# A change to a kernel

A Trainium2 kernel in raw Bass. Each change is traced through the code before it is run; then its result is given, and at the end why.

## The inputs

From the reference program:

~~~python
kernel_name = 'mk_prb_d2_jaxref_r8_3b51f5'
~~~

The reference program's inputs, by name, type and shape:

~~~text
L0_attn_x: float32 [1, 2048, 128]
L0_attn_gamma: float32 [128]
L0_attn_w_q: float32 [128, 1024]
L0_attn_w_kv: float32 [128, 2048]
L0_attn_null_kv: float32 [16, 4, 64]
L0_attn_q_scale: float32 [64]
L0_attn_k_scale: float32 [64]
L0_attn_w_out: float32 [1024, 128]
L0_ffn_ln_g: float32 [128]
L0_ffn_ln_b: float32 [128]
L0_ffn_Wr: float32 [128, 7]
L0_ffn_W1: float32 [7, 128, 512]
L0_ffn_W3: float32 [7, 128, 512]
L0_ffn_W2: float32 [7, 512, 128]
L0_ffn_W1s: float32 [128, 512]
L0_ffn_W3s: float32 [128, 512]
L0_ffn_W2s: float32 [512, 128]
L1_attn_W_q: float32 [128, 128]
L1_attn_b_q: float32 [128]
L1_attn_W_k: float32 [128, 128]
L1_attn_b_k: float32 [128]
L1_attn_W_v: float32 [128, 128]
L1_attn_b_v: float32 [128]
L1_attn_W_o: float32 [128, 128]
L1_attn_b_o: float32 [128]
L1_ffn_Wg: float32 [128, 8]
L1_ffn_W1: float32 [8, 128, 512]
L1_ffn_b1: float32 [8, 512]
L1_ffn_W2: float32 [8, 512, 128]
L1_ffn_b2: float32 [8, 128]
~~~

## The kernel

This version passes the check below. Parts that the changes do not touch are left out, as marked.

~~~python
from contextlib import ExitStack
import numpy as np
import concourse.bass as bass
from concourse import mybir
ALU = mybir.AluOpType
ACT = mybir.ActivationFunctionType
# ... lines 7 to 12 stand in the diff
T = 2048
NT = T // P
QW = 512
NQB = T // QW
TPQ = QW // P
EPS = 1e-5
BIG = 1e30
E = 8
F = 512
# ... lines 22 to 27 stand in the diff
NULLS = 2
KW = NULLS + T
# ... lines 30 to 40 left out
def chain(eng, sem):
    count = [0]
    def link(ins):
        count[0] += 1
        ins.then_inc(sem, 1)
        eng.wait_ge(sem, count[0])
# ... lines 47 to 50 left out
def chunks0():
    out = []
    for qt in range(NT):
        end, at, n = NULLS + P * (qt + 1), 0, 0
# ... lines 55 to 91 left out
def prepare(nc, mem, layer, dram):
    routed = E - 1 if layer == 0 else E
    capacity = CAP0 if layer == 0 else CAP1
    with ExitStack() as ctx:
        def sb(name, shape, dt=F32):
            return ctx.enter_context(nc.sbuf_tensor(f"{name}_{layer}", shape, dt))
        def sem(name):
            return ctx.enter_context(nc.semaphore(f"{name}_{layer}"))
        xn = sb("xn", [P, NT, D])
        cen = sb("cen", [P, NT, D])
# ... lines 102 to 108 stand in the diff
        soft = sb("soft", [P, NT, E])
        eq = sb("eq", [P, NT, E])
        cand = sb("cand", [P, NT, E])
        mask = sb("mask", [P, 2, NT, E])
        maskb = sb("maskb", [P, 2, NT, E], BF16)
# ... lines 114 to 120 stand in the diff
        ps_log = ctx.enter_context(nc.psum_tensor(f"ps_log_{layer}", [P, NT, 32], F32))
        ps_cnt = ctx.enter_context(nc.psum_tensor(f"ps_cnt_{layer}", [P, 2 * NT * E], F32))
        ps_tot = ctx.enter_context(nc.psum_tensor(f"ps_tot_{layer}", [P, 2 * NT * E], F32))
        x_loaded = sem("x_loaded")
        consts_loaded = sem("consts_loaded")
        step = sem("step")
# ... lines 127 to 138 left out
        if layer == 0:
# ... lines 140 to 142 left out
            nk_hi = sb("nk_hi", [DH0, 2 * H0], F16)
            nk_lo = sb("nk_lo", [DH0, 2 * H0], F16)
# ... lines 145 to 151 stand in the diff
            b_o = sb("b_o", [P, D])
            gates_ready = sem("gates_ready")
            gates_turned = sem("gates_turned")
            bias_ready = sem("bias_ready")
        block = ctx.enter_context(nc.Block())
        @block.sync
        def _(sp):
            if layer == 0:
                sp.dma_start(mem.acc[:, :, :], dram["x"].rearrange("(t p) d -> p t d", p=P)).then_inc(x_loaded, 16)
                sp.dma_start(mem.ident[:, :], dram["ident"]).then_inc(consts_loaded, 16)
                sp.dma_start(mem.mask_q[:, :], dram["mask_q"]).then_inc(consts_loaded, 16)
                sp.dma_start(mem.mask_k[:, :], dram["mask_k"]).then_inc(consts_loaded, 16)
                sp.dma_start(mem.lower[:, :], dram["lower"]).then_inc(consts_loaded, 16)
                sp.dma_start(vecs[:, :], dram["vecs"]).then_inc(consts_loaded, 16)
                sp.dma_start(nk[:, :], dram["null_k"]).then_inc(consts_loaded, 16)
                sp.dma_start(mem.scales[:, :], dram["scales"]).then_inc(consts_loaded, 16)
            else:
# ... lines 169 to 176 stand in the diff
            link(dve.memset(ones_row[:, :], 1.0))
            if layer == 0:
                link(dve.memset(mem.minus_half[:, :], -0.5))
            if layer == 0:
# ... lines 181 to 183 left out
                layer_norm(link, dve, xn[:, :, :], mem.y[:, :, :], cen[:, :, :], sq[:, :, :], col,
                           lambda ins: ins.then_inc(normed, 1), var_ready, rstd_ready, 2)
# ... lines 186 to 261 left out
            for e in range(E):
                link(dve.tensor_tensor_scan(before[:, :, e], ones_row[:, :], total[:, :, e], 0.0, ALU.mult, ALU.add))
            link(dve.tensor_tensor(before[:, :, :], before[:, :, :], total[:, :, :], ALU.subtract))
            pos_t = pos[:, :, :, :].rearrange("p k t e -> p (k t) e")
            mask_t = mask[:, :, :, :].rearrange("p k t e -> p (k t) e")
            link(dve.tensor_tensor(pos_t, before[:, :, :], ps_cnt[:, :].rearrange("p (t e) -> p t e", e=E), ALU.add))
# ... lines 268 to 282 stand in the diff
                                       b_o[:, :].unsqueeze(1).to_broadcast([P, NT, D]), ALU.add))
                for n in range(NQB):
                    dve.wait_ge(bias_ready, n + 1)
                    acc = mem.acc[:, TPQ * n:TPQ * n + TPQ, :].rearrange("p t d -> p (t d)")
# ... lines 287 to 292 stand in the diff
            if layer == 0:
                pool.wait_ge(var_ready, 3)
                pool.tensor_tensor(nkcol[:, 1:2], nkcol[:, 0:1], mem.minus_half[0:2 * H0, 0:1], ALU.pow).then_inc(rstd_ready, 1)
        @block.scalar
        def _(act):
            if layer == 0:
                act.wait_ge(consts_loaded, loads)
            for n in range(NQB):
                cols = slice(QW * n, QW * n + QW)
                act.wait_ge(tiles_turned, TPQ * n + TPQ)
                if layer == 0:
                    act.activation(mem.yaT[:, cols], turned[n][:, :], ACT.Copy, scale=vecs[:, 0:1]).then_inc(act_read, 1)
            act.wait_ge(diff_ready, 1)
            act.activation(small[:, 7, :], small[:, 6, :], ACT.Exp).then_inc(exp_ready, 1)
            if layer == 1:
                act.activation(soft[:, :, :], soft[:, :, :], ACT.Exp).then_inc(exp_ready, 1)
            else:
                act.activation(soft[:, 0, :], small[:, 6, 0:E], ACT.Copy).then_inc(exp_ready, 1)
        @block.tensor
        def _(pe):
# ... lines 313 to 315 left out
            for t in range(NT):
                at = P * (t % TPQ)
# ... lines 318 to 327 left out
            chosen = maskb[:, :, :, :].rearrange("p k t e -> p (k t e)")
            pe.matmul(ps_cnt[:, :], mem.lower_b[:, :], chosen, start=True, stop=True).then_inc(counted, 1)
            pe.matmul(ps_tot[:, :], mem.ones_b[:, :], chosen, start=True, stop=True).then_inc(counted, 1)
            if layer == 1:
                pe.wait_ge(gates_ready, 1)
                pe.transpose(ps_cnt[:, 0:P], gates_flat[:, :], mem.ident[:, :]).then_inc(gates_turned, 1)
                pe.wait_ge(gates_ready, 2)
# ... lines 335 to 340 stand in the diff
            return ctx.enter_context(nc.sbuf_tensor(f"f_{name}_{layer}", shape, dt))
        def sem(name):
            return ctx.enter_context(nc.semaphore(f"f_{name}_{layer}"))
# ... lines 344 to 349 stand in the diff
            w3 = [sb(f"w3{k}", [P, F]) for k in range(2)]
            act_out = sb("act_out", [P, 2, QW])
# ... lines 352 to 373 stand in the diff
                sp.dma_start(w1[k][:, :], flat(d_w1[bass.ds(e, 1), :, :])).then_inc(loaded[k], 16)
                sp.dma_start(w2[k][:, :, :].rearrange("p c d -> p (c d)"), flat(d_w2[bass.ds(e, 1), :, :])).then_inc(loaded[k], 16)
                if gated:
# ... lines 377 to 460 stand in the diff
PROJ_AT = spread(range(NT), SLOT_HEAD, 23, NB0)
TRANS_AT = spread(range(2 * NQB), 28, TURN_AT, NB0)
# ... lines 463 to 466 left out
NPROB = 8
# ... lines 468 to 482 left out
def done_by(kind, n, more, first, x=None):
    done = 0
    for part in range(2):
        for units in misc_units(part, more, first):
            for unit in units:
                done += 1
                if unit == (kind, n) and x in (None, part):
                    return done
def before_step(i, first):
    return MISC_FIRST if first else i * MISC_PER + (MISC_FIRST - 2)
AFTER_LAST = before_step(PAIRS, False) - PROJECT - 1
# ... lines 494 to 500 stand in the diff
        def sem(name):
            return ctx.enter_context(nc.semaphore(f"a0_{name}"))
        def banks(name, n):
            return [ctx.enter_context(nc.psum_tensor(f"a0_{name}{k}", [P, QW], F32)) for k in range(n)]
# ... lines 505 to 530 left out
        out_t = sb("out_t", [P, T])
        maxima = sb("maxima", [P, NT, MAXCH])
        max_all = sb("max_all", [P, NT])
# ... lines 534 to 543 stand in the diff
        rows_loaded = sem("rows_loaded")
# ... lines 545 to 564 left out
        added = sem("added")
        block = ctx.enter_context(nc.Block())
# ... lines 567 to 628 left out
            def transpose(c, bank):
                at = P * (c // NQB)
                for j in range(TPQ):
                    mm = pe.transpose(ps_misc[bank][:, P * j:P * j + P], raw[:, TPQ * (c % NQB) + j, at:at + P],
                                      mem.ident[:, :])
                mm.then_inc(misc_full, 1)
# ... lines 635 to 837 left out
        def _(pool):
# ... lines 839 to 864 left out
            def step(i, more, first=False):
                base = before_step(i, first)
                for x, b, _, _, _ in steps(more, first):
                    if b > 0:
                        add(i, x, b, base, more, first)
                    if x == 0 and more:
                        if b in POWER_AT:
                            power(i + 1, POWER_AT[b])
            link = chain(pool, zeroed)
            link(pool.memset(ones_col[:, :], 1.0))
            for x in range(2):
                link(pool.memset(q_rest[x][DH0:P, :], 0.0))
                link(pool.memset(q_max[x][DH0:P, :], 0.0))
# ... lines 878 to 883 stand in the diff
            step(PAIRS - 1, False)
        @block.vector
        def _(dve):
            def unit(kind, n, full, bank, pairs, turns):
# ... lines 888 to 893 left out
                elif kind == "trans":
                    cols = slice(QW * (n % NQB), QW * (n % NQB) + QW)
# ... lines 896 to 904 left out
                elif kind == "den":
                    at = TPQ * n[1]
                    dve.reciprocal(rden[:, at:at + TPQ], ps[:, 0:TPQ]).then_inc(misc_done, 1)
                elif kind == "out":
                    dve.wait_ge(misc_done, full - 1)
                    for j in range(TPQ):
                        t = TPQ * n[1] + j
                        ins = dve.scalar_tensor_tensor(out=mem.acc[:, t, :], in0=ps[:, P * j:P * j + P],
# ... lines 913 to 937 left out
            def step(i, more, first=False):
                base = before_step(i, first)
                done = 0
# ... lines 941 to 962 left out
            for c in range(2 * NQB):
                unit("trans", c, NT + c + 1, (NT + c) % 2, None, None)
            dve.wait_ge(head_loaded[0], 16 * HEAD_LOADS)
            for c in range(NC0):
                chunk(c, c + 1)
            finish_max(0, NC0, 0)
            unit("turn", 0, PROJECT + 1, PROJECT % 2, None, None)
            step(0, True, first=True)
            with dve.Fori(1, PAIRS - 1) as i:
                step(i, True)
# ... lines 973 to 978 stand in the diff
TURN_AT1 = 17
SCALE1 = float(1 / np.sqrt(np.float32(DH1)))
# ... lines 981 to 1000 left out
def project1(nc, mem, dram, parts, values_all):
    with ExitStack() as ctx:
        def sb(name, shape, dt=F32):
            return ctx.enter_context(nc.sbuf_tensor(f"p1_{name}", shape, dt))
        def sem(name):
            return ctx.enter_context(nc.semaphore(f"p1_{name}"))
        w = sb("w", [P, 3 * P])
        bias = sb("bias", [P, 3 * P])
# ... lines 1009 to 1014 left out
        turned = sb("turned", [P, NT, P])
        part = sb("part", [P, 2, PARTS, NT, P], BF16)
        part_t = sb("part_t", [P, 2, T], BF16)
        ps = [ctx.enter_context(nc.psum_tensor(f"p1_ps{k}", [P, QW], F32)) for k in range(2)]
        ps_t = [ctx.enter_context(nc.psum_tensor(f"p1_pt{k}", [P, 2 * QW], BF16)) for k in range(4)]
        loaded = sem("loaded")
        projected = sem("projected")
        step = sem("step")
        raw_ready = sem("raw_ready")
        v_step = sem("v_step")
        parts_ready = sem("parts_ready")
# ... lines 1026 to 1031 stand in the diff
            sp.dma_start(w[:, :], dram["w_qkv1"]).then_inc(loaded, 16)
            sp.dma_start(bias[:, :], dram["b_qkv1"].to_broadcast([P, 3 * P])).then_inc(loaded, 16)
            sp.dma_start(rope[:, :, :, :].rearrange("p c t f -> p (c t f)"), dram["rope"]).then_inc(loaded, 16)
            for n in range(2 * PARTS):
                sp.wait_ge(turned_read, 2 * n + 2)
                sp.dma_start(parts[n // PARTS, n % PARTS, :, :], part_t[:, n % 2, :]).then_inc(stored[n % 2], 16)
            for k in range(2):
                sp.wait_ge(stored[k], 16 * PARTS)
        @block.tensor
        def _(pe):
            pe.wait_ge(loaded, 48)
# ... lines 1043 to 1047 left out
            for n in range(2 * PARTS):
                pe.wait_ge(parts_ready, n + 1)
                for half in range(2):
# ... lines 1051 to 1053 left out
                    for j in range(NT // 2):
                        mm = pe.transpose(ps_t[u % 4][:, P * j:P * j + P],
# ... lines 1056 to 1058 left out
        def _(act):
            for n in range(2 * PARTS):
                for half in range(2):
                    u = 2 * n + half
                    act.wait_ge(turned_full, u + 1)
                    if n >= 2:
                        act.wait_ge(stored[n % 2], 16 * (n // 2))
                    act.copy(part_t[:, n % 2, 2 * QW * half:2 * QW * (half + 1)], ps_t[u % 4][:, :]).then_inc(turned_read, 1)
        @block.gpsimd
        def _(pool):
            pool.memset(values_all[:, :, :, :, :], 1.0).then_inc(v_step, 1)
            pool.wait_ge(v_step, 1)
            pool.wait_ge(raw_ready, NT)
            for a in range(2):
# ... lines 1073 to 1078 stand in the diff
            for t in range(NT):
                dve.wait_ge(projected, t + 1)
                dve.tensor_tensor(raw[:, t, :], ps[t % 2][:, 0:3 * P], bias[:, :], ALU.add).then_inc(raw_ready, 1)
            dve.wait_ge(raw_ready, NT)
            cos, sin = rope[:, 0, :, :], rope[:, 1, :, :]
            for k in range(2):
                even, odd = raw[:, :, P * k:P * k + 64], raw[:, :, P * k + 64:P * k + P]
# ... lines 1086 to 1094 left out
                for n in range(PARTS):
                    ins = dve.tensor_copy(part[:, k, n, :, :], turned[:, :, :])
                    ins.then_inc(parts_ready, 1)
                    dve.wait_ge(parts_ready, PARTS * k + n + 1)
                    if n < PARTS - 1:
                        link(dve.tensor_tensor(turned[:, :, :], turned[:, :, :], part[:, k, n, :, :], ALU.subtract))
def attention1(nc, mem, dram):
    with ExitStack() as outer:
# ... lines 1103 to 1108 stand in the diff
        def sb(name, shape, dt=F32):
            return ctx.enter_context(nc.sbuf_tensor(f"a1_{name}", shape, dt))
        def sem(name):
            return ctx.enter_context(nc.semaphore(f"a1_{name}"))
# ... lines 1113 to 1125 left out
        scratch = nc.dram_tensor("max_rows1", (2, 2 * NT, P), BF16).ap()
        ps_st = [ctx.enter_context(nc.psum_tensor(f"a1_st{k}", [P, 2, QW], F32)) for k in range(2)]
# ... lines 1128 to 1133 stand in the diff
        out_loaded = [sem(f"out_loaded{x}") for x in range(2)]
        st_full = sem("st_full")
# ... lines 1136 to 1147 left out
        block = ctx.enter_context(nc.Block())
# ... lines 1149 to 1157 left out
        def _(sp):
# ... lines 1159 to 1178 left out
            def step(i, more):
                turn_row(1, 2 * i + 1, 1 + i * MISC_PER1 + before1("turn", 1 - 1, 0, more))
                if more:
                    sp.wait_ge(pv_done, i * (2 * NS1) + NS1)
                    load_group(0, 2 * i + 2)
                    sp.wait_ge(misc_done, 1 + i * MISC_PER1 + before1("out", 0, NQB - 1, more))
                    load_out(0, 2 * i + 2)
                    turn_row(0, 2 * i + 2, 1 + i * MISC_PER1 + before1("turn", 1, 0, more))
                    sp.wait_ge(pv_done, i * (2 * NS1) + 2 * NS1)
                    load_group(1, 2 * i + 3)
                    sp.wait_ge(misc_done, 1 + i * MISC_PER1 + MISC_PER1)
                    load_out(1, 2 * i + 3)
# ... lines 1191 to 1200 left out
        def _(pool):
            link = chain(pool, zeroed)
            for x in range(2):
                for a in range(2):
# ... lines 1205 to 1210 stand in the diff
                qt, _, lo, hi = CHUNKS1[c]
                if free is not None:
                    pe.wait_ge(mx_done, free)
                bank = ps_mx[static % 2]
                diag = hi == P * (qt + 1)
                mm = pe.matmul(bank[:, 0:hi - lo], qs[x][a][0:STACK, P * qt:P * qt + P], ks[x][a][0:STACK, lo:hi],
                               start=True, stop=not diag)
                if diag:
                    mm = pe.matmul(bank[:, hi - lo - P:hi - lo], mem.ident_b[:, :], mem.mask_qb[:, :], start=False, stop=True)
                mm.then_inc(mx_full, 1)
# ... lines 1221 to 1225 left out
            def scores(x, a, s):
# ... lines 1227 to 1230 left out
                cols = slice(QW * qb + c0, QW * qb + QW)
                for k in range(2):
                    keys = slice(P * (2 * m + k), P * (2 * m + k) + P)
                    masked = diag or (2 * m + k >= TPQ * qb)
                    mm = pe.matmul(bank[:, k, c0:QW], ks[x][a][0:ROW_SHIFT + 1, keys], qs[x][a][0:ROW_SHIFT + 1, cols],
                                   start=True, stop=not masked)
                    if masked:
                        mm = pe.matmul(bank[:, k, c0:c0 + P * (k + 1)], mem.ident_b[:, :],
# ... lines 1239 to 1300 left out
        def _(act):
            def step(i):
                for n in range(2 * NS1):
                    s = n % NS1
                    qb, m = SLOTS1[s]
                    c0 = max(P * (2 * m - TPQ * qb), 0)
                    for a in range(2):
                        act.wait_ge(st_full, i * (4 * NS1) + 2 * n + a + 1)
                        if n >= 2:
                            act.wait_ge(pv_done, i * (2 * NS1) + n - 1)
                        act.activation(prob[:, n % 2, a, :, c0:QW], ps_st[a][:, :, c0:QW], ACT.Exp,
                                       scale=SCALE1).then_inc(exp_done, 1)
            with act.Fori(0, GROUPS // 2) as i:
                step(i)
        @block.vector
        def _(dve):
# ... lines 1317 to 1330 left out
            def step(i, more):
# ... lines 1332 to 1334 left out
                for n, x, s, maxes, units in slots(more):
# ... lines 1336 to 1341 left out
                    for kind, gx, qb in units:
# ... lines 1343 to 1351 left out
                        else:
                            dve.wait_ge(misc_full, full)
                            acc = mem.acc[:, TPQ * qb:TPQ * qb + TPQ, :].rearrange("p t d -> p (t d)")
# ... lines 1355 to 1363 left out
            for a in range(2):
                for c in range(NC1):
                    chunk(a, c, n, n + 1)
                    n += 1
            finish_max(n, 0)
            turn(None, 1)
# ... lines 1370 to 1375 stand in the diff
        block = ctx.enter_context(nc.Block())
        @block.sync
        def _(sp):
            sp.dma_start(out.rearrange("(t p) d -> p t d", p=P), mem.acc[:, :, :]).then_inc(stored, 16)
            sp.wait_ge(stored, 16)
def build(nc, dram, out, phases="0af1AFs"):
    mem = Memory()
    with ExitStack() as ctx:
        def sb(name, shape, dt=F32):
            return ctx.enter_context(nc.sbuf_tensor(name, shape, dt))
        mem.acc = sb("acc", [P, NT, D])
# ... lines 1387 to 1393 stand in the diff
        mem.mask_q = sb("mask_qf", [P, P])
        mem.mask_k = sb("mask_kf", [P, 2 * P])
        mem.mask_qb = sb("mask_qb", [P, P], BF16)
        mem.mask_kb = sb("mask_kb", [P, 2 * P], BF16)
        mem.lower = sb("lower_f", [P, P])
        mem.lower_b = sb("lower_b", [P, P], BF16)
        mem.ones_b = sb("ones_b", [P, P], BF16)
        mem.minus_half = sb("minus_half", [P, 4 * NT])
        mem.scales = sb("scales_s", [P, 2])
# ... lines 1403 to 1418 stand in the diff
    return np.array([start * start ** n for n in range(H0)], np.float32)
def constants():
    f = np.float32
    p = np.arange(P)
    c = {"ident": np.eye(P, dtype=f)}
    later = p[None, :] > p[:, None]
# ... lines 1425 to 1430 stand in the diff
    blocks = np.arange(-(TPQ * (NQB - 1)), TPQ)
    table = np.zeros((H0, P, len(blocks) + 1 + NT), f)
    dist = (P * blocks[None, :] + p[:, None] - ALIBI_REF).astype(f)
    s16 = s.astype(np.float16).astype(f)
# ... lines 1435 to 1497 left out
    arrays, dram = {}, {}
# ... lines 1499 to 1502 left out
        dram[name] = nc.dram_tensor(f"in_{name}", a.shape, mybir.dt.from_np(a.dtype), kind="ExternalInput").ap()
# ... lines 1504 to 1507 left out
~~~

## The check

Each version is built for the chip and then run in the instruction-level simulator with its race detector on. The run must end, and the outputs must be finite and agree with the reference within bounds. A version can fail by a data race, a semaphore race, a deadlock, NaN or inf, wrong values, a read of memory that it has not written, or a refusal by the build. The simulator fills memory that was never written with NaN and refuses most reads of bytes that still belong to an earlier tile.

## Change 1, to the kernel above

~~~diff
--- before.py
+++ after.py
@@ -7,6 +7,7 @@
 F32 = mybir.dt.float32
 F16 = mybir.dt.float16
 BF16 = mybir.dt.bfloat16
+U32 = mybir.dt.uint32
 AX_X = mybir.AxisListType.X
 P = 128
 D = 128
@@ -22,6 +23,13 @@
 FC = F // P
 CAP0 = 366
 CAP1 = 2 * 2 * T // E
+ROUTED = (E - 1, E)
+CAPACITY = (CAP0, CAP1)
+BLOCK_W = (CAP0, QW)
+BLOCKS_PER = (1, CAP1 // QW)
+SLOTS = (ROUTED[0] * CAP0, ROUTED[1] * CAP1)
+ZERO_W = 2048
+CHOICES = 2 * NT
 H0 = 16
 DH0 = 64
 PAIRS = H0 // 2
@@ -102,7 +110,7 @@
         sq = sb("sq", [P, NT, D])
         col = sb("col", [P, 5, NT])
         w_router = sb("w_router", [P, E])
-        vecs = sb("vecs", [P, 3])
+        vecs = mem.vecs
         expert_less = sb("expert_less", [P, NT, E])
         logits = sb("logits", [P, NT, E])
         logits2 = sb("logits2", [P, NT, E])
@@ -114,7 +122,9 @@
         pos = sb("pos", [P, 2, NT, E])
         total = sb("total", [P, 2 * NT, E])
         before = sb("before", [P, 2 * NT, E])
-        small = sb("small", [P, 12, NT])
+        small = sb("small", [P, 14, NT])
+        keep_slot = sb("keep_slot", [P, 2, CHOICES])
+        spare = sb("spare", [P, CHOICES])
         pair = sb("pair", [P, 2, NT])
         ones_row = sb("ones_row", [P, 2 * NT])
         turned = [ctx.enter_context(nc.psum_tensor(f"turned{n}_{layer}", [P, QW], F32)) for n in range(NQB)]
@@ -145,7 +155,11 @@
             ps_null = ctx.enter_context(nc.psum_tensor("ps_null", [DH0, 2 * H0], F32))
             nk_ready = sem("nk_ready")
             nk_turned = sem("nk_turned")
+            zeros = sb("zeros", [P, ZERO_W])
+            zeros_ready = sem("zeros_ready")
+            zeros_stored = sem("zeros_stored")
         else:
+            gates = sb("gates", [P, NT, E])
             gates_flat = sb("gates_flat", [P, NT * E])
             gates_T = sb("gates_T", [P, P])
             b2 = sb("b2", [P, NT * D])
@@ -169,8 +183,19 @@
                 sp.dma_start(b2[:, :], dram["b2_1"]).then_inc(consts_loaded, 16)
                 sp.dma_start(b_o[:, :], dram["b_o"].to_broadcast([P, D])).then_inc(consts_loaded, 16)
             sp.dma_start(w_router[:, 0:routed], dram["router0" if layer == 0 else "router1"]).then_inc(consts_loaded, 16)
+            sp.dma_start(spare[:, :], dram[f"spare{layer}"]).then_inc(consts_loaded, 16)
             sp.dma_start(expert_less[:, :, :], dram["expert_less"].rearrange("p (t e) -> p t e", e=E)).then_inc(consts_loaded, 16)
-        loads = 16 * (9 if layer == 0 else 4)
+            if layer == 0:
+                sp.wait_ge(zeros_ready, 1)
+                fills = 0
+                for n in range(2):
+                    rows = mem.expert_in[n][0:SLOTS[n], :].rearrange("r d -> (r d)").rearrange("(p a) -> p a", p=P)
+                    for at in range(0, SLOTS[n], ZERO_W):
+                        end = min(at + ZERO_W, SLOTS[n])
+                        sp.dma_start(rows[:, at:end], zeros[:, 0:end - at]).then_inc(zeros_stored, 16)
+                        fills += 1
+                sp.wait_ge(zeros_stored, 16 * fills)
+        loads = 16 * (10 if layer == 0 else 5)
         @block.vector
         def _(dve):
             link = chain(dve, step)
@@ -268,15 +293,24 @@
             link(dve.tensor_tensor(pos_t, pos_t, mask_t, ALU.mult))
             place = small[:, 10:12, :].rearrange("p k t -> p (k t)")
             link(dve.reduce_sum(place, pos_t, AX_X))
-            link(dve.tensor_scalar(place, place, float(capacity), None, ALU.is_lt))
+            keep, slot = keep_slot[:, 0, :], keep_slot[:, 1, :]
+            link(dve.tensor_scalar(keep, place, float(capacity), None, ALU.is_lt))
+            chosen = small[:, 12:14, :].rearrange("p k t -> p (k t)")
+            for k, first in enumerate((first1, first2)):
+                link(dve.tensor_scalar(small[:, 12 + k, :], first, 100.0, float(capacity), ALU.add, ALU.mult))
+            link(dve.tensor_tensor(slot, chosen, place, ALU.add))
+            link(dve.tensor_tensor(slot, slot, keep, ALU.mult))
+            link(dve.tensor_copy(mem.slot_from[layer][:, :], slot))
+            link(dve.tensor_scalar(place, keep, -1.0, 1.0, ALU.mult, ALU.add))
+            link(dve.tensor_tensor(place, place, spare[:, :], ALU.mult))
+            link(dve.tensor_tensor(slot, slot, place, ALU.add))
+            link(dve.tensor_copy(mem.slot_to[layer][:, :], slot))
             pair_t = pair[:, :, :].rearrange("p k t -> p (k t)")
-            link(dve.tensor_tensor(pair_t, pair_t, place, ALU.mult))
-            link(dve.tensor_tensor(pos_t, mask_t, pair_t.unsqueeze(2).to_broadcast([P, 2 * NT, E]), ALU.mult))
-            link(dve.tensor_tensor(mem.gates[:, :, :], pos[:, 0, :, :], pos[:, 1, :, :], ALU.add))
-            if layer == 0:
-                link(dve.memset(mem.gates[:, :, E - 1:E], 1.0))
-            else:
-                dve.tensor_copy(gates_flat[:, :], mem.gates[:, :, :].rearrange("p t e -> p (t e)")).then_inc(gates_ready, 1)
+            link(dve.tensor_tensor(mem.weights[layer][:, :], pair_t, keep, ALU.mult))
+            if layer == 1:
+                link(dve.tensor_tensor(pos_t, mask_t, mem.weights[layer][:, :].unsqueeze(2).to_broadcast([P, 2 * NT, E]), ALU.mult))
+                link(dve.tensor_tensor(gates[:, :, :], pos[:, 0, :, :], pos[:, 1, :, :], ALU.add))
+                dve.tensor_copy(gates_flat[:, :], gates[:, :, :].rearrange("p t e -> p (t e)")).then_inc(gates_ready, 1)
                 dve.wait_ge(gates_turned, 1)
                 dve.tensor_copy(gates_T[:, :], ps_cnt[:, 0:P]).then_inc(gates_ready, 1)
                 link(dve.tensor_tensor(mem.acc[:, :, :], mem.acc[:, :, :],
@@ -287,6 +321,8 @@
                     link(dve.tensor_tensor(acc, acc, turned[n][:, :], ALU.add))
         @block.gpsimd
         def _(pool):
+            if layer == 0:
+                pool.memset(zeros[:, :], 0.0).then_inc(zeros_ready, 1)
             for turn in range(2 if layer == 0 else 1):
                 pool.wait_ge(var_ready, turn + 1)
                 pool.tensor_tensor(col[:, 4, :], col[:, 3, :], mem.minus_half[:, 0:NT], ALU.pow).then_inc(rstd_ready, 1)
@@ -335,6 +371,24 @@
                 for n in range(NQB):
                     pe.matmul(turned[n][:, :], gates_T[:, :], b2[:, QW * n:QW * n + QW],
                               start=True, stop=True).then_inc(bias_ready, 1)
+def scatter(pool, mem, layer, scattered):
+    for c in range(CHOICES):
+        pool.indirect_dma_start(mem.expert_in[layer][:, :], bass.IndirectOffsetOnAxis(ap=mem.slot_to[layer][:, c:c + 1], axis=0),
+                                mem.y[:, c % NT, :], None).then_inc(scattered, 16)
+    pool.wait_ge(scattered, 16 * CHOICES)
+def gather(pool, mem, layer, back, gathered):
+    for c in range(CHOICES):
+        pool.indirect_dma_start(back[:, c, :], None, mem.expert_out[layer][:, :],
+                                bass.IndirectOffsetOnAxis(ap=mem.slot_from[layer][:, c:c + 1], axis=0)).then_inc(gathered, 16)
+    pool.wait_ge(gathered, 16 * CHOICES)
+def combine(dve, mem, layer, back, gathered, combined):
+    dve.wait_ge(gathered, 16 * CHOICES)
+    for c in range(CHOICES):
+        t = c % NT
+        if c == NT:
+            dve.wait_ge(combined, NT)
+        dve.scalar_tensor_tensor(out=mem.acc[:, t, :], in0=back[:, c, :], scalar=mem.weights[layer][:, c:c + 1],
+                                 in1=mem.acc[:, t, :], op0=ALU.mult, op1=ALU.add).then_inc(combined, 1)
 def experts(nc, mem, layer, dram):
     with ExitStack() as ctx:
         def sb(name, shape, dt=F32):
@@ -344,6 +398,10 @@
         def banks(name, n):
             return [ctx.enter_context(nc.psum_tensor(f"f_{name}{k}_{layer}", [P, QW], F32)) for k in range(n)]
         gated = layer == 0
+        routed, width, per = ROUTED[layer], BLOCK_W[layer], BLOCKS_PER[layer]
+        tiles = [(at, min(P, width - at)) for at in range(0, width, P)]
+        shared = NQB if gated else 0
+        step_blocks = 2 * per
         w1 = [sb(f"w1{k}", [P, F]) for k in range(2)]
         w2 = [sb(f"w2{k}", [P, FC, D]) for k in range(2)]
         if gated:
@@ -352,22 +410,46 @@
             ps_b = banks("ps_b", 2)
         else:
             b1 = [sb(f"b1{k}", [P, FC]) for k in range(2)]
+        rows = [sb(f"rows{k}", [P, TPQ, D]) for k in range(2)]
+        x_t = [sb(f"x_t{k}", [P, QW]) for k in range(2)]
+        hidden = sb("hidden", [P, 2, FC, QW])
+        result = [sb(f"result{k}", [P, TPQ, D]) for k in range(2)]
+        ps_x = banks("ps_x", 2)
         ps_a = banks("ps_a", 2)
         ps_y = banks("ps_y", 2)
-        hidden = sb("hidden", [P, 2, FC, QW])
-        gate = sb("gate", [P, 2, NT])
+        moved = sem("moved")
         loaded = [sem(f"loaded{k}") for k in range(2)]
+        rows_loaded = [sem(f"rows_loaded{k}") for k in range(2)]
+        turned = sem("turned")
+        x_ready = sem("x_ready")
         up_done = sem("up_done")
         act_done = sem("act_done")
         hidden_ready = sem("hidden_ready")
         down_done = sem("down_done")
-        added = sem("added")
-        gate_ready = sem("gate_ready")
+        y_read = sem("y_read")
+        stored = [sem(f"stored{k}") for k in range(2)]
         block = ctx.enter_context(nc.Block())
         per_load = 16 * 3
-        UPS = NQB * FC
+        whole, odd = divmod(width, P)
+        row_dmas = 16 * (2 if odd else 1)
         d_w1 = dram["w1_0" if gated else "w1_1"]
         d_w2 = dram["w2_0" if gated else "w2_1"]
+        in_rows = mem.expert_in[layer][0:SLOTS[layer], :].rearrange("(g r) d -> g r d", r=width)
+        out_rows = mem.expert_out[layer].rearrange("(g r) d -> g r d", r=width)
+        all_blocks = routed * per
+        def run(eng, step):
+            loops = (routed - 2) // 2
+            with eng.Fori(0, loops) as i:
+                step(i, step_blocks)
+            for i in range(loops, (routed + 1) // 2):
+                step(i, min(step_blocks, all_blocks - i * step_blocks))
+        def is_block(g):
+            return not isinstance(g, int) or g < all_blocks
+        def pieces(sb_rows, dram_block):
+            flat_block = dram_block.rearrange("o r d -> (o r) d")
+            yield sb_rows[:, 0:whole, :], flat_block[0:P * whole, :].rearrange("(c p) d -> p c d", p=P)
+            if odd:
+                yield sb_rows[0:odd, whole, :], flat_block[P * whole:width, :]
         @block.sync
         def _(sp):
             def load(k, e):
@@ -377,84 +459,160 @@
                     sp.dma_start(w3[k][:, :], flat(dram["w3_0"][bass.ds(e, 1), :, :])).then_inc(loaded[k], 16)
                 else:
                     sp.dma_start(b1[k][:, :], flat(dram["b1_1"][bass.ds(e, 1), :, :])).then_inc(loaded[k], 16)
+            def load_rows(k, g):
+                for here, there in pieces(rows[k], in_rows[bass.ds(g, 1), :, :]):
+                    sp.dma_start(here, there).then_inc(rows_loaded[k], 16)
+            def step(i, blocks):
+                for n in range(blocks):
+                    g = i * step_blocks + n
+                    if is_block(g + 2):
+                        sp.wait_ge(turned, g + 1)
+                        load_rows(n % 2, g + 2)
+                    if n % per == per - 1 and is_block(g + per * 2):
+                        sp.wait_ge(down_done, g + (shared + 1))
+                        load(n // per, i * 2 + (n // per + 2))
+                    sp.wait_ge(y_read, g + (shared + 1 + 2))
+                    for here, there in pieces(result[n % 2], out_rows[bass.ds(g, 1), :, :]):
+                        sp.dma_start(there, here).then_inc(stored[n % 2], 16)
+            if gated:
+                load(1, E - 1)
             load(0, 0)
+            if gated:
+                sp.wait_ge(down_done, shared)
             load(1, 1)
-            with sp.Fori(0, E // 2 - 1) as i:
-                for k in range(2):
-                    sp.wait_ge(down_done, (2 * i + k + 1) * NQB)
-                    load(k, 2 * i + k + 2)
+            if gated:
+                sp.wait_ge(moved, 16 * CHOICES)
+            load_rows(0, 0)
+            load_rows(1, 1)
+            run(sp, step)
+            for k in range(2):
+                sp.wait_ge(stored[k], row_dmas * ((all_blocks + 1 - k) // 2 + 1))
+        if gated:
+            @block.gpsimd
+            def _(pool):
+                scatter(pool, mem, layer, moved)
         @block.tensor
         def _(pe):
-            def up(k, q, f, unit):
-                if unit is not None:
-                    pe.wait_ge(hidden_ready, unit)
-                bank = f % 2
-                rows = slice(P * f, P * f + P)
-                cols = slice(QW * q, QW * q + QW)
-                mm = pe.matmul(ps_a[bank][:, :], w1[k][:, rows], mem.hT[:, cols], start=True, stop=True)
+            def turn_rows(i, n):
+                k = n % 2
+                pe.wait_ge(rows_loaded[k], i * (per * row_dmas) + (n // 2 + 1) * row_dmas)
+                for c, (at, count) in enumerate(tiles):
+                    mm = pe.transpose(ps_x[k][:, at:at + count], rows[k][0:count, c, :], mem.ident[0:count, 0:count])
+                mm.then_inc(turned, 1)
+            def up(k, src, w, f, free):
+                if free is not None:
+                    pe.wait_ge(hidden_ready, free)
+                at = slice(P * f, P * f + P)
+                mm = pe.matmul(ps_a[f % 2][:, 0:w], w1[k][:, at], src, start=True, stop=True)
                 if gated:
-                    mm = pe.matmul(ps_b[bank][:, :], w3[k][:, rows], mem.hT[:, cols], start=True, stop=True)
+                    mm = pe.matmul(ps_b[f % 2][:, 0:w], w3[k][:, at], src, start=True, stop=True)
                 mm.then_inc(up_done, 1)
-            def down(k, q, ready, free):
+            def down(k, b, where, ready, free):
                 pe.wait_ge(hidden_ready, ready)
-                pe.wait_ge(added, free)
-                for j in range(TPQ):
+                pe.wait_ge(y_read, free)
+                for at, count in where:
                     for f in range(FC):
-                        mm = pe.matmul(ps_y[q % 2][:, P * j:P * j + P], hidden[:, q % 2, f, P * j:P * j + P],
+                        mm = pe.matmul(ps_y[b][0:count, at:at + D], hidden[:, b, f, at:at + count],
                                        w2[k][:, f, :], start=(f == 0), stop=(f == FC - 1))
                 mm.then_inc(down_done, 1)
-            with pe.Fori(0, E // 2) as i:
-                for k in range(2):
-                    pe.wait_ge(loaded[k], i * per_load + per_load)
-                    for q in range(NQB):
-                        n = UPS * k + FC * q
-                        for f in range(FC):
-                            up(k, q, f, i * (2 * UPS) + n + f - 1 if n + f >= 2 else None)
-                            if f == 1 and q > 0:
-                                down(k, q - 1, i * (2 * UPS) + n, i * (2 * NQB) + max(NQB * k + q - 2, 0) + 1)
-                    down(k, NQB - 1, i * (2 * UPS) + UPS * (k + 1), i * (2 * NQB) + NQB * k + NQB - 2 + 1)
+            def step(i, blocks):
+                for n in range(blocks):
+                    g = i * step_blocks + n
+                    k = n // per
+                    src = x_t[n % 2][:, 0:width]
+                    if n % per == 0:
+                        pe.wait_ge(loaded[k], (i + (k if gated else 0)) * per_load + per_load)
+                    pe.wait_ge(x_ready, g + 1)
+                    for f in range(FC):
+                        up(k, src, width, f, g * FC + (shared * FC + f - 1) if n > 0 or f >= 2 else None)
+                        if f == 0 and is_block(g + 1):
+                            turn_rows(*((i, n + 1) if n + 1 < step_blocks else (i + 1, 0)))
+                        if f == 1 and n > 0:
+                            down((n - 1) // per, (n - 1) % 2, tiles, (g + shared) * FC, g + shared)
+                down((blocks - 1) // per, (blocks - 1) % 2, tiles, g * FC + (shared + 1) * FC, g + (shared + 1))
+            if gated:
+                pe.wait_ge(loaded[1], per_load)
+                full_tiles = [(P * j, P) for j in range(TPQ)]
+                for q in range(NQB):
+                    for f in range(FC):
+                        unit = FC * q + f
+                        up(1, mem.hT[:, QW * q:QW * q + QW], QW, f, unit - 1 if unit >= 2 else None)
+                        if f == 1 and q > 0:
+                            down(1, (q - 1) % 2, full_tiles, FC * q, q)
+                down(1, (NQB - 1) % 2, full_tiles, FC * NQB, NQB)
+            turn_rows(0, 0)
+            run(pe, step)
         @block.scalar
         def _(act):
-            with act.Fori(0, E // 2) as i:
-                for k in range(2):
-                    for q in range(NQB):
-                        for f in range(FC):
-                            n = UPS * k + FC * q + f
-                            act.wait_ge(up_done, i * (2 * UPS) + n + 1)
-                            if gated:
-                                if n >= 2:
-                                    act.wait_ge(hidden_ready, i * (2 * UPS) + n - 1)
-                                act.activation(act_out[:, f % 2, :], ps_a[f % 2][:, :], ACT.Silu).then_inc(act_done, 1)
-                            else:
-                                act.wait_ge(loaded[k], i * per_load + per_load)
-                                act.activation(hidden[:, q % 2, f, :], ps_a[f % 2][:, :], ACT.Gelu,
-                                               bias=b1[k][:, f:f + 1]).then_inc(hidden_ready, 1)
+            def unit(k, b, w, f, done, n):
+                act.wait_ge(up_done, done)
+                if gated:
+                    if n is not None:
+                        act.wait_ge(hidden_ready, n)
+                    act.activation(act_out[:, f % 2, 0:w], ps_a[f % 2][:, 0:w], ACT.Silu).then_inc(act_done, 1)
+                else:
+                    act.activation(hidden[:, b, f, 0:w], ps_a[f % 2][:, 0:w], ACT.Gelu,
+                                   bias=b1[k][:, f:f + 1]).then_inc(hidden_ready, 1)
+            def step(i, blocks):
+                for n in range(blocks):
+                    g = i * step_blocks + n
+                    k = n // per
+                    if not gated and n % per == 0:
+                        act.wait_ge(loaded[k], i * per_load + per_load)
+                    for f in range(FC):
+                        unit(k, n % 2, width, f, g * FC + (shared * FC + f + 1), g * FC + (shared * FC + f - 1))
+            for q in range(shared):
+                for f in range(FC):
+                    u = FC * q + f
+                    unit(1, q % 2, QW, f, u + 1, u - 1 if u >= 2 else None)
+            run(act, step)
         @block.vector
         def _(dve):
-            def add_up(k, q, done, at):
+            def gate_unit(b, w, f, done):
+                dve.wait_ge(act_done, done)
+                dve.tensor_tensor(hidden[:, b, f, 0:w], act_out[:, f % 2, 0:w], ps_b[f % 2][:, 0:w],
+                                  ALU.mult).then_inc(hidden_ready, 1)
+            def turn_x(g, b):
+                dve.wait_ge(turned, g + 1)
+                if gated:
+                    dve.tensor_scalar(x_t[b][:, 0:width], ps_x[b][:, 0:width], mem.vecs[:, 1:2], mem.vecs[:, 2:3],
+                                      ALU.mult, ALU.add).then_inc(x_ready, 1)
+                else:
+                    dve.tensor_copy(x_t[b][:, 0:width], ps_x[b][:, 0:width]).then_inc(x_ready, 1)
+            def take(b, done, before):
                 dve.wait_ge(down_done, done)
-                for j in range(TPQ):
-                    t = TPQ * q + j
-                    ins = dve.scalar_tensor_tensor(out=mem.acc[:, t, :], in0=ps_y[q % 2][:, P * j:P * j + P],
-                                                   scalar=gate[:, k, t:t + 1], in1=mem.acc[:, t, :],
-                                                   op0=ALU.mult, op1=ALU.add)
-                ins.then_inc(added, 1)
-            dve.memset(gate[:, :, :], 0.0).then_inc(added, 1)
-            with dve.Fori(0, E // 2) as i:
-                for k in range(2):
-                    dve.wait_ge(added, i * (2 * NQB) + NQB * k + 1)
-                    dve.tensor_copy(gate[:, k, :].unsqueeze(2), mem.gates[:, :, bass.ds(2 * i + k, 1)]).then_inc(gate_ready, 1)
-                    dve.wait_ge(gate_ready, i * 2 + k + 1)
-                    for q in range(NQB):
-                        for f in range(FC):
-                            n = UPS * k + FC * q + f
-                            if gated:
-                                dve.wait_ge(act_done, i * (2 * UPS) + n + 1)
-                                dve.tensor_tensor(hidden[:, q % 2, f, :], act_out[:, f % 2, :], ps_b[f % 2][:, :],
-                                                  ALU.mult).then_inc(hidden_ready, 1)
-                            if f == FC - 1 and q > 0:
-                                add_up(k, q - 1, i * (2 * NQB) + NQB * k + q, None)
-                    add_up(k, NQB - 1, i * (2 * NQB) + NQB * (k + 1), None)
+                dve.wait_ge(stored[b], before)
+                for here, there in ([(result[b][:, 0:whole, :], ps_y[b][:, 0:P * whole])] +
+                                    ([(result[b][0:odd, whole:whole + 1, :], ps_y[b][0:odd, P * whole:P * whole + D])] if odd else [])):
+                    ins = dve.tensor_copy(here.rearrange("p c d -> p (c d)"), there)
+                ins.then_inc(y_read, 1)
+            def add_shared(q):
+                dve.wait_ge(down_done, q + 1)
+                acc = mem.acc[:, TPQ * q:TPQ * q + TPQ, :].rearrange("p t d -> p (t d)")
+                dve.tensor_tensor(acc, ps_y[q % 2][:, :], acc, ALU.add).then_inc(y_read, 1)
+            def step(i, blocks):
+                for n in range(blocks):
+                    g = i * step_blocks + n
+                    for f in range(FC):
+                        if f == 1 and is_block(g + 1):
+                            turn_x(g + 1, (n + 1) % 2)
+                        if gated:
+                            gate_unit(n % 2, width, f, g * FC + (shared * FC + f + 1))
+                        if f == FC - 1 and n > 0:
+                            take((n - 1) % 2, g + shared, i * (per * row_dmas) + ((n - 1) // 2 + 1) * row_dmas)
+                take((blocks - 1) % 2, g + (shared + 1), i * (per * row_dmas) + ((blocks - 1) // 2 + 1) * row_dmas)
+            dve.memset(result[0][:, 0, 0:1], 0.0).then_inc(y_read, 2)
+            dve.memset(result[0][:, 0, 1:2], 0.0).then_inc(stored[0], row_dmas)
+            dve.memset(result[1][:, 0, 0:1], 0.0).then_inc(stored[1], row_dmas)
+            for q in range(shared):
+                for f in range(FC):
+                    gate_unit(q % 2, QW, f, FC * q + f + 1)
+                    if f == FC - 1 and q > 0:
+                        add_shared(q - 1)
+            if gated:
+                add_shared(NQB - 1)
+            turn_x(0, 0)
+            run(dve, step)
 SLOT_HEAD = 8
 MAX_AT = spread(range(NC0), SLOT_HEAD, 33, NB0)
 TURN_AT = 35
@@ -494,7 +652,7 @@
 def upto(x, qb):
     return REAL0 * x + sum(TPQ * q + TPQ for q in range(qb + 1))
 HEAD_LOADS = 12
-def attention0(nc, mem, dram):
+def attention0(nc, mem, dram, routed=True):
     with ExitStack() as ctx:
         def sb(name, shape, dt=F32):
             return ctx.enter_context(nc.sbuf_tensor(f"a0_{name}", shape, dt))
@@ -534,10 +692,13 @@
         neg_max = sb("neg_max", [P, NT], F16)
         max_row = sb("max_row", [NT, P], F16)
         scratch = nc.dram_tensor("max_rows", (2, NT, P), F16).ap()
+        back = sb("back", [P, CHOICES, D])
         ps_st = banks("ps_st", 2)
         ps_ot = banks("ps_ot", 2)
         ps_mx = banks("ps_mx", 2)
         ps_misc = banks("ps_misc", 2)
+        gathered = sem("gathered")
+        combined = sem("combined")
         w_loaded = sem("w_loaded")
         wo_loaded = sem("wo_loaded")
         zeroed = sem("zeroed")
@@ -878,6 +1039,8 @@
                 link(pool.memset(k_ext[x][DH0:P, :], 0.0))
             for g in range(NQB):
                 power(0, g)
+            if routed:
+                gather(pool, mem, 0, back, gathered)
             step(0, True, first=True)
             with pool.Fori(1, PAIRS - 1) as i:
                 step(i, True)
@@ -973,6 +1136,8 @@
             step(PAIRS - 1, False)
             for n, kind in enumerate(("den", "out")):
                 unit(kind, (-1, NQB - 1), AFTER_LAST + n + 1, (AFTER_LAST + n) % 2, None, None)
+            if routed:
+                combine(dve, mem, 0, back, gathered, combined)
 SLOTS1 = [(qb, m) for qb in range(NQB) for m in range(TPQ * (qb + 1) // 2)]
 NS1 = len(SLOTS1)
 MAX_AT1 = spread([(a, c) for a in range(2) for c in range(NC1)], 4, 16, NS1)
@@ -1026,6 +1191,7 @@
         turned_full = sem("turned_full")
         turned_read = sem("turned_read")
         stored = [sem(f"stored{k}") for k in range(2)]
+        scattered = sem("scattered")
         block = ctx.enter_context(nc.Block())
         @block.sync
         def _(sp):
@@ -1073,6 +1239,7 @@
                 v = raw[:, :, 2 * P:3 * P].rearrange("p t (g a d) -> p g t a d", a=2, d=DH1)
                 pool.tensor_copy(values_all[:, :, :, a, 0:DH1], v[:, :, :, a, :]).then_inc(v_step, 1)
                 pool.wait_ge(v_step, a + 2)
+            scatter(pool, mem, 1, scattered)
         @block.vector
         def _(dve):
             link = chain(dve, step)
@@ -1103,6 +1270,7 @@
         parts = nc.dram_tensor("parts1", (2, PARTS, P, T), BF16).ap()
         values_all = outer.enter_context(nc.sbuf_tensor("values_all", [P, GROUPS, NT, 2, 32], F32))
         project1(nc, mem, dram, parts, values_all)
+        experts(nc, mem, 1, dram)
         attend1(nc, mem, dram, parts, values_all)
 def attend1(nc, mem, dram, parts, values_all):
     with ExitStack() as ctx:
@@ -1128,6 +1296,9 @@
         ps_ot = ctx.enter_context(nc.psum_tensor("a1_ot", [P, QW], F32))
         ps_mx = [ctx.enter_context(nc.psum_tensor(f"a1_mx{k}", [P, QW], F32)) for k in range(2)]
         ps_misc = ctx.enter_context(nc.psum_tensor("a1_misc", [P, QW], F32))
+        back = sb("back", [P, CHOICES, D])
+        gathered = sem("gathered")
+        combined = sem("combined")
         zeroed = sem("zeroed")
         select_loaded = sem("select_loaded")
         loaded = [sem(f"loaded{x}") for x in range(2)]
@@ -1205,6 +1376,7 @@
                     link(pool.memset(qs[x][a][:, :], 0.0))
                     link(pool.memset(ks[x][a][:, :], 0.0))
                     link(pool.memset(ks[x][a][ROW_SHIFT:ROW_SHIFT + 1, :], 1.0))
+            gather(pool, mem, 1, back, gathered)
         @block.tensor
         def _(pe):
             def chunk(x, a, c, static, free):
@@ -1370,6 +1542,7 @@
             with dve.Fori(0, GROUPS // 2 - 1) as i:
                 step(i, True)
             step(GROUPS // 2 - 1, False)
+            combine(dve, mem, 1, back, gathered, combined)
 def store(nc, mem, out):
     with ExitStack() as ctx:
         stored = ctx.enter_context(nc.semaphore("stored"))
@@ -1387,7 +1560,12 @@
         mem.y = sb("y", [P, NT, D])
         mem.hT = sb("hT", [P, T])
         mem.yaT = sb("yaT", [P, T])
-        mem.gates = sb("gates", [P, NT, E])
+        mem.vecs = sb("vecs", [P, 3])
+        mem.slot_to = [sb(f"slot_to{n}", [P, CHOICES], U32) for n in range(2)]
+        mem.slot_from = [sb(f"slot_from{n}", [P, CHOICES], U32) for n in range(2)]
+        mem.weights = [sb(f"weights{n}", [P, CHOICES]) for n in range(2)]
+        mem.expert_in = [nc.dram_tensor(f"expert_in{n}", (SLOTS[n] + 2 * T, D), F32).ap() for n in range(2)]
+        mem.expert_out = [nc.dram_tensor(f"expert_out{n}", (SLOTS[n], D), F32).ap() for n in range(2)]
         mem.ident = sb("ident_f", [P, P])
         mem.ident_b = sb("ident_b", [P, P], BF16)
         mem.ident_h = sb("ident_h", [P, P], F16)
@@ -1403,16 +1581,13 @@
         mem.null_ops = sb("null_ops", [P, H0, 66], F16)
         if "0" in phases:
             prepare(nc, mem, 0, dram)
-        if "a" in phases:
-            attention0(nc, mem, dram)
         if "f" in phases:
             experts(nc, mem, 0, dram)
+        if "a" in phases:
+            attention0(nc, mem, dram, "f" in phases)
         if "1" in phases:
             prepare(nc, mem, 1, dram)
-        if "A" in phases:
-            attention1(nc, mem, dram)
-        if "F" in phases:
-            experts(nc, mem, 1, dram)
+        attention1(nc, mem, dram)
         store(nc, mem, out)
 def slopes():
     start = 2.0 ** (-2.0 ** (-(np.log2(H0) - 3.0)))
@@ -1425,6 +1600,8 @@
     c["mask_q"] = np.where(later, f(-BIG), f(0)).astype(f)
     c["mask_k"] = np.concatenate([np.full((P, P), -BIG, f),
                                   np.where(later.T, f(-BIG), f(0)).astype(f)], 1)
+    for n in range(2):
+        c[f"spare{n}"] = (SLOTS[n] + P * np.arange(CHOICES)[None, :] + p[:, None]).astype(f)
     c["lower"] = later.astype(f)
     c["expert_less"] = np.tile(np.arange(E, dtype=f) - 100, (P, NT)).astype(f)
     s = slopes()
~~~

### Trace

1. Hunks in order.
 - Constants: U32, SLOTS = (7·366 = 2562, 8·1024 = 8192), BLOCK_W = (366, 512), BLOCKS_PER = (1, 2), CHOICES = 32.
 - `prepare`: vecs moves to `mem`; `small` grows to 14 rows; adds `keep_slot`, `spare`, `zeros` (8 KiB), fills of `expert_in`, `slot_to`, `slot_from`, `weights`. `gates` is kept only in layer 1.
 - New `scatter`, `gather`, `combine`. `experts` is rewritten over capacity blocks with new PSUM banks `ps_x` and semaphores `moved`, `rows_loaded`, `turned`, `x_ready`, `y_read`, `stored`.
 - `attention0` and `attend1`: `back` (16 KiB), `gathered`, `combined`. `project1`: scatter of layer 1.
 - `build`: layer-0 experts run before `attention0`, layer-1 experts inside `attention1`. `constants`: `spare0`, `spare1`.

2. Load counts in `prepare`. Layer 0 raises `consts_loaded` for ident, mask_q, mask_k, lower, vecs, nk, scales, router, spare and expert_less: 10, matching `16 * (10 ...)`. Layer 1 has b2, b_o, router, spare and expert_less: 5. The counts agree.

3. Fills. `rows` gives 2562 and 8192 floats per partition, so 2 and 4 DMAs. The pool memset raises `zeros_ready` first, and SP waits 96 at the end. Scatter runs in later blocks, so padding is zero rather than NaN. Spare rows reach SLOTS + 128·31 + 127 = SLOTS + 4095, inside `SLOTS[n] + 2 * T`.

4. Slot numbers. `expert_less` is e − 100; `ALU.add` 100 and `ALU.mult` capacity give e·capacity if `first1` and `first2` hold the chosen entry; their definition is left out. A dropped choice gives `slot_from` 0 and a unique spare row in `slot_to`. The Trainium skill's DMA page requires scatter indices to be unique within one DMA; kept positions and spare rows are distinct. Column c is k·NT + t in place, pair and spare alike, matching `c % NT`.

5. PSUM in `experts`. Layer 0 holds ps_b 2, ps_x 2, ps_a 2, ps_y 2: exactly 8 banks. Layer 1 holds 6. The SBUF total of attention0 cannot be formed from the printed lines.

6. Block loop. Layer 0: loops = 2, then i = 2 with 2 blocks and i = 3 with min(2, 1) = 1; blocks 0 to 6. Weight loads reach e = 6 at g = 4. Layer 1: loops = 3, then i = 3 with 4 blocks; at g = 11 the load is e = 2·2 + 3 = 7. No trip goes past the arrays.

7. Rows. Width 366 gives whole = 2, odd = 110, row_dmas = 32. Tiles are (0,128), (128,128), (256,110); the last transpose reads `rows[k][0:110, 2, :]`, just what `pieces` loads. Turn of block n waits per·32·i + (n//2+1)·32; load of g + 2 waits `turned` g + 1. Two loads of one semaphore are therefore never in flight together.

8. Weights on `loaded[1]`: the shared expert is load one, e = 1 load two, issued after `down_done` 4. PE asks (0 + 1)·48 + 48 = 96 for the first routed k = 1. Right.

9. Can `x_t` or `ps_x` be overwritten early? DVE writes x_t for g + 1 after `turned` g + 2; that transpose is issued after up(g, 0), behind every read of block g − 1, and the skill's TensorE page says MATMULs complete in program order. PE writes ps_x of g + 1 after `x_ready` g + 1, past the read of g − 1. Both closed.

10. Down and take. y_read starts at 2; the down of unit m waits m + 1, so m − 1 reads are done: first m = 0 waits 1, a middle m = 3 waits 4, the last m = 10 waits 11. For block g, take waits (g//2 + 1)·row_dmas, the memset supplying the first. SP's end wait asks 5·32 and 4·32 in layer 0, 9·16 for both in layer 1. All reachable.

11. Are the DVE increments legal? `then_inc(stored[0], row_dmas)` adds 32 (16 in layer 1) from a memset to a semaphore that DMAs also raise. The Trainium skill's DMA page says to dedicate a DMA semaphore, zero at first DMA use. Ordering is sound, because the store waits for a `y_read` that follows the take's wait on `stored`. Whether the builder objects to a compute increment above 1 is not shown; some risk remains.

12. Deadlock? SP at g waits y_read g + shared + 3, that is, take(g). PE block g + 1 needs rows g + 1, loaded at SP step g − 1, and weights for it, loaded after down(g − 1) at the latest. take(g) needs down(g), in block g + 1 at f = 1 or the step's end. turn_rows(g + 2) comes after up(g + 1, 0) and needs rows loaded at SP step g, before that step's y_read wait. No cycle.

13. hidden and act_out. The up of unit u waits hidden_ready u − 1; at a step's first two units the previous down has waited for all earlier units. Layer 1's Gelu rewrites hidden after up_done of g, which is behind down(g − 2) on PE. Closed.

14. `combine` and what precedes it. The last lines of attention0's vector stream are `unit(kind, (-1, NQB - 1), ...)` for "den" and "out". The out unit issues `scalar_tensor_tensor(out=mem.acc[:, t, :]` for t = 12 to 15, having waited `misc_done, full - 1`, which covers the den, not itself. Then combine does `dve.wait_ge(gathered, 16 * CHOICES)`, a semaphore raised by gather DMAs, and at c = 12 reads `in1=mem.acc[:, 12, :]`. Does any printed line order that read after the out write? `combined` is waited only at c == NT. gathered says nothing of those out writes.

15. Does a same-engine read after write need a wait? The skill's VectorE page states that the pipeline flush does not make one safe. It also says one intervening DVE op removed the stale read in its measurement, and twelve combine operations intervene, so silicon might be right. A detector working by semaphores sees no edge. The code supports the strict reading: the removed expert loop waited `added` between experts, and combine itself waits `combined` 16 operations after the write of the same acc tile. Lines 913 to 937 are left out, so a closing wait there is possible, though the out unit's own wait on full − 1 suggests none.

16. The tail of attend1 has the same form: `step(GROUPS // 2 - 1, False)`, then combine on acc last written by an "out" unit. Lines 1355 to 1363 are left out.

17. Remaining places. gather reads expert_out after the experts block; all SLOTS rows are stored, so slot 0 is finite for dropped choices. Scatter of layer 1 in project1 ends in `wait_ge(scattered, 512)` before experts(1). add_shared adds ps_y to acc tiles disjoint across q.

18. Weighing. The block pipeline closes throughout. The one unclosed place is acc between the last out unit and combine, with no printed semaphore edge. Smaller risks are the compute increments of 2 and 32, and SBUF space. The forecast is a data race on mem.acc, short of certainty because the tail of the out unit is unseen.

Verdict before the run: it fails with a data race (chance of passing: 42 in 100).

### Result

The version failed with a data race.

~~~text
RaceCondition: Single-core race (core 0)
READ(acc) without proper synchronization with prior op WRITE(acc) which is DVE instruction #1520, but this READ is only synchronized with DVE instructions through #1519.
Prior Instruction I-8384 : DVE TensorScalarPtr wait:S[a0_misc_done]>=335 out=[dt.float32@acc_set+1536:[[2048, 128], [1, 128]]] in=[dt.float32@a0_ps_misc1_set:[[512, 128], [1, 128]], dt.float32@a0_rden_set+12:[[16, 128], [1, 1]], dt.float32@acc_set+1536:[[2048, 128], [1, 128]]] op0=AluOpType.mult reverse0=False op1=AluOpType.add reverse1=False apply_transpose=False is_tensor_scalar_addr=False is_scalar_tensor_tensor=True is_tensor_tensor_scan=False negate_second_output=False 
Current Instruction I-8401 : DVE TensorScalarPtr out=[dt.float32@acc_set+1536:[[2048, 128], [1, 128]]] in=[dt.float32@a0_back_set+1536:[[4096, 128], [1, 128]], dt.float32@weights0_set+12:[[32, 128], [1, 1]], dt.float32@acc_set+1536:[[2048, 128], [1, 128]]] op0=AluOpType.mult reverse0=False op1=AluOpType.add reverse1=False apply_transpose=False is_tensor_scalar_addr=False is_scalar_tensor_tensor=True is_tensor_tensor_scan=False negate_second_output=False  update:S[a0_combined]++1
~~~

## Trying a fix

Steps 14 and 15 found it: I-8401 is `combine` at c = 12 (acc offset 1536), reading what out-unit instruction #1520 wrote after `a0_misc_done` 335. A wait on combine's first operation supplies the missing edge, and also covers the attend1 tail of step 16.

~~~diff
--- before.py
+++ after.py
@@ -386,6 +386,6 @@
     for c in range(CHOICES):
         t = c % NT
-        if c == NT:
-            dve.wait_ge(combined, NT)
+        if c in (1, NT):
+            dve.wait_ge(combined, c)
         dve.scalar_tensor_tensor(out=mem.acc[:, t, :], in0=back[:, c, :], scalar=mem.weights[layer][:, c:c + 1],
                                  in1=mem.acc[:, t, :], op0=ALU.mult, op1=ALU.add).then_inc(combined, 1)
~~~

At c = 1 the wait takes in the first combine operation, and with it every earlier DVE instruction, #1520 to #1523 included, before tile 12 is read. Later increments are ordered after the wait, so the count is safe and reachable. Left open: tile 0 at c = 0 in attend1, likely ordered through its single `ps_misc` bank, and the layer-1 scatter, experts and gather, which the run had not reached. Passing is likely. Chance of passing: 82 in 100.

The patched version passed the check.

The pass confirms that the wait at c = 1 cures the fault for the check: a semaphore now orders the last "out" writes before tile 12 is read. The patched version was not run on a chip. The forecast's order for tile 0 in `attend1` is a guess at left-out lines; the pass fits it, but no run tested that tail alone. No other place to mend shows.

## Why change 1 failed

The rule that decides the case builds on the Trainium skill's VectorE page, by which the pipeline flush does not make a same-engine read after a write safe: on VectorE, queue order alone does not order the two for the check, intervening operations or not, so a wait or an explicit drain has to supply the order. In the kernel before the change, the gated add stood in the separate `experts` block, so the block boundary likely ordered it after the "out" writes.

On a chip no harm follows by the code and the pages: for tile 12, three "out" and twelve `combine` operations lie between write and read, and that page measured one intervening operation as removing the stale read. It also reports that AWS's compiler treats such a read as needing a semaphore. No chip run is shown.

On a chip. Only the checker objects to this; by the code and the pages no harm to the result on a chip follows (not run).

The trace in hindsight. The forecast was right. Steps 14 and 15 decided it: they named tile 12, the wait on `full - 1` and the missing edge.

Those steps leaned on lines 913 to 937, which are left out; the message settles that no wait there closes the pair. Step 16 rested on left-out lines of `attend1`. The first run stopped in layer 0, and the patched wait stands in the shared `combine`, so no run shows whether layer 1 would have raced without it.

The doubts of steps 11 and 5 also close: the memset increments of `row_dmas` and the added buffers remain in the patched version, which passed, so the builder accepts both.

To carry over. When a change appends an operation that reads a shared tile after another loop on the same VectorE queue, check that some wait covers that loop's last writes to the tile. A wait on a DMA semaphore that nothing orders after those writes, or a wait on the step before them, does not.
